# Re-interleaving the drain of the last two token blocks across the scalar, tensor and vector engine streams

A Trainium2 kernel in raw Bass, reviewed for correctness before it was run.

## The reference

~~~python
import numpy as np
import jax
import jax.numpy as jnp
def _softmax(x, axis=-1):
    return jax.nn.softmax(x, axis=axis)
def _gelu(x):
    return jax.nn.gelu(x, approximate=True)
def _silu(x):
    return jax.nn.silu(x)
def _sigmoid(x):
    return jax.nn.sigmoid(x)
def _layernorm(x, axis=-1, eps=1e-05):
    m = jnp.mean(x, axis=axis, keepdims=True)
    v = jnp.var(x, axis=axis, keepdims=True)
    return (x - m) / jnp.sqrt(v + eps)
def _scatter_add(tgt, idx, src, axis=0):
    return tgt.at[idx].add(src)
def _segment_sum(src, seg, n):
    return jax.ops.segment_sum(src, seg, n)
kernel_name = 'mk_seq_preln_d1_jaxref_r2_c3e78d'
def setup_inputs(seed: int=0):
    np.random.seed(seed)
    _w = jnp.asarray
    def _L0_attn_setup():
        import jax, jax.numpy as jnp
        import numpy as np
        DIM, H, C = (512, 16, 64)
        D = DIM // H
        GATE_HID = 16
        key = jax.random.key(seed)
        ks = jax.random.split(key, 8)
        B, L = (2, 1024)
        def xav(k, fan_in, fan_out):
            return jax.random.normal(k, (fan_in, fan_out), jnp.float32) * np.sqrt(2.0 / (fan_in + fan_out))
        return {'x': jax.random.normal(ks[0], (B, L, DIM), jnp.float32), 'Wq': xav(ks[1], DIM, DIM), 'bq': jnp.zeros((DIM,), jnp.float32), 'Wk': xav(ks[2], DIM, DIM), 'bk': jnp.zeros((DIM,), jnp.float32), 'Wv': xav(ks[3], DIM, DIM), 'bv': jnp.zeros((DIM,), jnp.float32), 'Wg1': xav(ks[4], DIM, GATE_HID), 'bg1': jnp.zeros((GATE_HID,), jnp.float32), 'Wg2': xav(ks[5], GATE_HID, H * D), 'bg2': jnp.zeros((H * D,), jnp.float32)}
    _L0_attn_in = _L0_attn_setup()
    def _L0_ffn_setup():
        import jax, jax.numpy as jnp
        import numpy as np
        B, S, D = (1, 1024, 512)
        E, K, F = (64, 8, 384)
        SF = 384
        C = 256
        ROUTED_SCALE = 1.0
        def _moe_forward(x, router_w, w_gate, w_up, w_down, ws_gate_up, ws_down):
            T = x.shape[0]
            logits = x.astype(jnp.float32) @ router_w.T
            probs = jax.nn.softmax(logits, axis=-1)
            topk_w, topk_ids = jax.lax.top_k(probs, K)
            topk_w = topk_w / jnp.sum(topk_w, axis=-1, keepdims=True)
            topk_w = topk_w.astype(x.dtype)
            N = T * K
            flat_e = topk_ids.reshape(-1)
            flat_w = topk_w.reshape(-1)
            tok = jnp.arange(N) // K
            onehot = flat_e[:, None] == jnp.arange(E)[None, :]
            pos = jnp.cumsum(onehot, axis=0)[jnp.arange(N), flat_e] - 1
            valid = pos < C
            idx = jnp.where(valid, flat_e * C + pos, E * C)
            x_buf = jnp.zeros((E * C + 1, x.shape[1]), x.dtype).at[idx].set(x[tok])
            xb = x_buf[:E * C].reshape(E, C, -1)
            g = jnp.einsum('ecd,edf->ecf', xb, w_gate)
            u = jnp.einsum('ecd,edf->ecf', xb, w_up)
            h = jax.nn.silu(g) * u
            y = jnp.einsum('ecf,efd->ecd', h, w_down).reshape(E * C, -1)
            safe = jnp.where(valid, idx, 0)
            contrib = y[safe] * (flat_w * valid.astype(flat_w.dtype))[:, None]
            routed = jax.ops.segment_sum(contrib, tok, num_segments=T)
            routed = routed * ROUTED_SCALE
            gu = x @ ws_gate_up
            sg, su = (gu[:, :SF], gu[:, SF:])
            shared = jax.nn.silu(sg) * su @ ws_down
            return routed + shared
        key = jax.random.key(seed)
        ks = jax.random.split(key, 7)
        w = 0.02
        return {'hidden_states': jax.random.normal(ks[0], (B, S, D), jnp.float32), 'router_w': jax.random.normal(ks[1], (E, D), jnp.float32) * w, 'w_gate': jax.random.normal(ks[2], (E, D, F), jnp.float32) * w, 'w_up': jax.random.normal(ks[3], (E, D, F), jnp.float32) * w, 'w_down': jax.random.normal(ks[4], (E, F, D), jnp.float32) * w, 'ws_gate_up': jax.random.normal(ks[5], (D, 2 * SF), jnp.float32) * w, 'ws_down': jax.random.normal(ks[6], (SF, D), jnp.float32) * w}
    _L0_ffn_in = _L0_ffn_setup()
    _d = {'L0_attn_x': _L0_attn_in['x'], 'L0_attn_Wq': _L0_attn_in['Wq'], 'L0_attn_bq': _L0_attn_in['bq'], 'L0_attn_Wk': _L0_attn_in['Wk'], 'L0_attn_bk': _L0_attn_in['bk'], 'L0_attn_Wv': _L0_attn_in['Wv'], 'L0_attn_bv': _L0_attn_in['bv'], 'L0_attn_Wg1': _L0_attn_in['Wg1'], 'L0_attn_bg1': _L0_attn_in['bg1'], 'L0_attn_Wg2': _L0_attn_in['Wg2'], 'L0_attn_bg2': _L0_attn_in['bg2'], 'L0_ffn_router_w': _L0_ffn_in['router_w'], 'L0_ffn_w_gate': _L0_ffn_in['w_gate'], 'L0_ffn_w_up': _L0_ffn_in['w_up'], 'L0_ffn_w_down': _L0_ffn_in['w_down'], 'L0_ffn_ws_gate_up': _L0_ffn_in['ws_gate_up'], 'L0_ffn_ws_down': _L0_ffn_in['ws_down']}
    _x0 = _d['L0_attn_x']
    _d['L0_attn_x'] = jax.random.normal(jax.random.fold_in(jax.random.key(seed), 1), (2, 8192, 512), dtype=_x0.dtype)
    del _x0
    return _d
def reference(L0_attn_x, L0_attn_Wq, L0_attn_bq, L0_attn_Wk, L0_attn_bk, L0_attn_Wv, L0_attn_bv, L0_attn_Wg1, L0_attn_bg1, L0_attn_Wg2, L0_attn_bg2, L0_ffn_router_w, L0_ffn_w_gate, L0_ffn_w_up, L0_ffn_w_down, L0_ffn_ws_gate_up, L0_ffn_ws_down):
    def _L0_attn_ref(x, Wq, bq, Wk, bk, Wv, bv, Wg1, bg1, Wg2, bg2):
        import jax, jax.numpy as jnp
        import numpy as np
        DIM, H, C = (512, 16, 64)
        D = DIM // H
        GATE_HID = 16
        B, L, dim = x.shape
        pad = -L % C
        if pad:
            x = jnp.pad(x, ((0, 0), (0, pad), (0, 0)))
        Lp = L + pad
        def proj(W, b):
            return (x @ W + b).reshape(B, Lp, H, D).transpose(0, 2, 1, 3)
        q, k, v = (proj(Wq, bq), proj(Wk, bk), proj(Wv, bv))
        gate = jax.nn.sigmoid(jax.nn.silu(x @ Wg1 + bg1) @ Wg2 + bg2)
        alpha = 0.9 * gate.reshape(B, Lp, H, D).transpose(0, 2, 1, 3) + 0.1
        Nc = Lp // C
        qc = q.reshape(B, H, Nc, C, D)
        kc = k.reshape(B, H, Nc, C, D)
        vc = v.reshape(B, H, Nc, C, D)
        scores = jnp.einsum('bhncd,bhnkd->bhnck', qc, kc) / np.sqrt(D).astype(np.float32)
        causal = jnp.tril(jnp.ones((C, C), bool))
        scores = jnp.where(causal, scores, -jnp.inf)
        intra = jnp.einsum('bhnck,bhnke->bhnce', jax.nn.softmax(scores, axis=-1), vc)
        intra = intra.reshape(B, H, Lp, D)
        def step(S, inp):
            q_t, k_t, v_t, a_t = inp
            inter_t = jnp.einsum('bhd,bhde->bhe', q_t, S)
            S = a_t[..., None] * S + k_t[..., None] * v_t[..., None, :]
            return (S, inter_t)
        xs = tuple((a.transpose(2, 0, 1, 3) for a in (q, k, v, alpha)))
        S0 = jnp.zeros((B, H, D, D), x.dtype)
        _, inter = jax.lax.scan(step, S0, xs)
        inter = inter.transpose(1, 2, 0, 3)
        out = (inter + intra).transpose(0, 2, 1, 3).reshape(B, Lp, dim)
        return out[:, :L]
    def _L0_ffn_ref(hidden_states, router_w, w_gate, w_up, w_down, ws_gate_up, ws_down):
        import jax, jax.numpy as jnp
        import numpy as np
        B, S, D = (1, 1024, 512)
        E, K, F = (64, 8, 384)
        SF = 384
        C = 256
        ROUTED_SCALE = 1.0
        def _moe_forward(x, router_w, w_gate, w_up, w_down, ws_gate_up, ws_down):
            T = x.shape[0]
            logits = x.astype(jnp.float32) @ router_w.T
            probs = jax.nn.softmax(logits, axis=-1)
            topk_w, topk_ids = jax.lax.top_k(probs, K)
            topk_w = topk_w / jnp.sum(topk_w, axis=-1, keepdims=True)
            topk_w = topk_w.astype(x.dtype)
            N = T * K
            flat_e = topk_ids.reshape(-1)
            flat_w = topk_w.reshape(-1)
            tok = jnp.arange(N) // K
            onehot = flat_e[:, None] == jnp.arange(E)[None, :]
            pos = jnp.cumsum(onehot, axis=0)[jnp.arange(N), flat_e] - 1
            valid = pos < C
            idx = jnp.where(valid, flat_e * C + pos, E * C)
            x_buf = jnp.zeros((E * C + 1, x.shape[1]), x.dtype).at[idx].set(x[tok])
            xb = x_buf[:E * C].reshape(E, C, -1)
            g = jnp.einsum('ecd,edf->ecf', xb, w_gate)
            u = jnp.einsum('ecd,edf->ecf', xb, w_up)
            h = jax.nn.silu(g) * u
            y = jnp.einsum('ecf,efd->ecd', h, w_down).reshape(E * C, -1)
            safe = jnp.where(valid, idx, 0)
            contrib = y[safe] * (flat_w * valid.astype(flat_w.dtype))[:, None]
            routed = jax.ops.segment_sum(contrib, tok, num_segments=T)
            routed = routed * ROUTED_SCALE
            gu = x @ ws_gate_up
            sg, su = (gu[:, :SF], gu[:, SF:])
            shared = jax.nn.silu(sg) * su @ ws_down
            return routed + shared
        b, s, d = hidden_states.shape
        x = hidden_states.reshape(-1, d)
        out = _moe_forward(x, router_w, w_gate, w_up, w_down, ws_gate_up, ws_down)
        return out.reshape(b, s, d)
    x = L0_attn_x
    x = x + _L0_attn_ref(_layernorm(x, axis=-1), L0_attn_Wq, L0_attn_bq, L0_attn_Wk, L0_attn_bk, L0_attn_Wv, L0_attn_bv, L0_attn_Wg1, L0_attn_bg1, L0_attn_Wg2, L0_attn_bg2)
    x = x + _L0_ffn_ref(_layernorm(x, axis=-1), L0_ffn_router_w, L0_ffn_w_gate, L0_ffn_w_up, L0_ffn_w_down, L0_ffn_ws_gate_up, L0_ffn_ws_down)
    return x
_drawn_inputs = setup_inputs
def setup_inputs(seed=0):
    import zlib
    import numpy as np
    out = dict(_drawn_inputs(seed))
    spreads = {'L0_attn_bq': (0.0, 0.1),
     'L0_attn_bk': (0.0, 0.1),
     'L0_attn_bv': (0.0, 0.1),
     'L0_attn_bg1': (0.0, 0.8),
     'L0_attn_bg2': (0.0, 0.1)}
    factors = {'L0_ffn_router_w': 8.0,
     'L0_ffn_w_gate': 8.0,
     'L0_ffn_w_up': 8.0,
     'L0_ffn_w_down': 8.0,
     'L0_ffn_ws_gate_up': 8.0,
     'L0_ffn_ws_down': 8.0}
    for name, (base, spread) in spreads.items():
        noise = np.random.default_rng([zlib.crc32(name.encode()), seed]).standard_normal(out[name].shape)
        drawn = base * np.exp(spread * noise) if base else spread * noise
        out[name] = jnp.asarray(drawn.astype(out[name].dtype))
    for name, factor in factors.items():
        out[name] = (out[name] * factor).astype(out[name].dtype)
    return out
~~~

## The kernel before

This version passed the check below.

Parts that the change does not touch are left out, as marked.

~~~python
import math
from contextlib import ExitStack
import concourse.bass as bass
from concourse import mybir
ACT = mybir.ActivationFunctionType
ALU = mybir.AluOpType
AX = mybir.AxisListType
f32, f32r, bf16, i32 = mybir.dt.float32, mybir.dt.float32r, mybir.dt.bfloat16, mybir.dt.int32
P = 128
DIM = 512
KC = DIM // P
H, D = 16, 32
C = 64
HC = C // 2
GH = 16
COPIES = (0, 32, 64)
GP = 128
BATCH, LEN = 2, 8192
NTOK = BATCH * LEN
TB = 256
NT = TB // P
NS = TB // HC
PAD = HC + 1
NCH = TB // C
NBLK = NTOK // TB
E, TOPK, CAP = 64, 8, 256
F = 384
FC = F // P
SLOTS = E * CAP
ST = CAP // P
ROW = DIM + E
EPS = 1e-5
SCALE = 1.0 / math.sqrt(D)
NEG = -3.0e38
NOWHERE = 32768
GB = 4
WPART = KC * F
WCOLS = 3 * WPART
AHEAD = 4
EARLY = (slice(0, AHEAD + 1), slice(AHEAD + 1, E))
PIECES = ([slice(i * WPART // 2, (i + 1) * WPART // 2) for i in range(4)]
          + [slice(2 * WPART + i * DIM, 2 * WPART + (i + 1) * DIM) for i in range(FC)])
JOBS = {
# ... lines 44 to 46 left out
ORDER = list(JOBS)
# ... lines 48 to 73 left out
def layer_kernel(nc, x, Wq, bq, Wk, bk, Wv, bv, Wg1, bg1, Wg2, bg2, router_w, w_gate, w_up, w_down,
# ... lines 75 to 78 left out
    norm_dram = nc.dram_tensor("norm_rows", (NTOK, ROW), f32, kind="Internal").ap()
    norm_rows = norm_dram.rearrange("(n t p) d -> n p t d", t=NT, p=P)
    counts_dram = nc.dram_tensor("token_counts", (E * NBLK, TB), bf16, kind="Internal").ap()
    ends_dram = nc.dram_tensor("block_ends", (E, NBLK), f32, kind="Internal").ap()
    with nc.allow_non_contiguous_dma(reason="small weights and per-row pieces"):
        phase_tokens(nc, x_rows, Wq, bq, Wk, bk, Wv, bv, Wg1, bg1, Wg2, bg2, router_w,
                     ws_gate_up, ws_down, out_rows, norm_rows, counts_dram, ends_dram)
# ... lines 86 to 88 left out
def phase_tokens(nc, x_rows, Wq, bq, Wk, bk, Wv, bv, Wg1, bg1, Wg2, bg2, router_w, ws_gate_up,
                 ws_down, out_rows, norm_rows, counts_dram, ends_dram):
    ctx = ExitStack()
    with ctx:
        def sb(name, shape, dt=f32):
            return ctx.enter_context(nc.sbuf_tensor(name, shape, dt))
        def sem(name):
            return ctx.enter_context(nc.semaphore(name))
# ... lines 97 to 118 left out
        X = [sb(f"X{i}", [P, NT, DIM]) for i in range(2)]
# ... lines 120 to 124 left out
        XN = sb("XN", [P, NT, DIM])
        XT = [sb(f"XT{i}", [P, KC, TB], f32r) for i in "hl"]
        XB = [sb(f"XB{i}", [P, KC, TB], f32r) for i in "hl"]
# ... lines 128 to 131 left out
        AL = sb("AL", [P, KC, NS * PAD])
        PV = sb("PV", [P, KC * NS, HC // 2])
        RI = sb("RI", [P, KC, TB])
        r_mid = sb("r_mid", [P, KC * NCH])
        QT = [sb(f"QT{i}", [P, KC, TB]) for i in range(2)]
        KT = [sb(f"KT{i}", [P, KC, TB]) for i in range(2)]
        QD = sb("QD", [P, KC, TB])
        KD = RI
        FS = [sb(f"FS{i}", [P, KC, NCH, 2]) for i in range(2)]
        FX = [sb(f"FX{i}", [P, KC, NCH - 1]) for i in range(2)]
        V = sb("V", [P, NT, DIM])
        KTok = sb("KTok", [P, NT, DIM])
        S = sb("S", [P, KC, D])
        U = sb("U", [P, KC, D])
        R = sb("R", [P, NCH, KC, D])
        MX = [sb(f"MX{i}", [P, 8]) for i in range(2)]
        PR = [sb(f"PR{i}", [P, 8, C]) for i in range(2)]
        SU = [sb(f"SU{i}", [P, 8]) for i in range(2)]
        RU = [sb(f"RU{i}", [P, 8]) for i in range(2)]
        AM = [sb(f"AM{i}", [P, 4, P]) for i in range(2)]
        WT = [sb(f"WT{i}", [P, 4, P]) for i in range(2)]
# ... lines 153 to 158 left out
        XR = sb("XR", [P, NT, ROW])
        LT = sb("LT", [2 * E, TB])
        LG = sb("LG", [P, NT, E])
        rmx = sb("rmx", [P, NT])
        PB = sb("PB", [P, NT, E])
# ... lines 164 to 166 left out
        RP = sb("RP", [P, NT, E])
        M = sb("M", [P, NT, E], bf16)
        PW = sb("PW", [P, NT, E])
        CT = [sb(f"CT{i}", [E, TB], bf16) for i in range(2)]
        ends = sb("ends", [E, NBLK + 1])
        TG = sb("TG", [P, TB])
        WG = sb("WG", [P, TB])
        HT = [sb(f"HT{i}", [P, FC, TB], f32r) for i in "hl"]
        bank = [ctx.enter_context(nc.psum_tensor(f"bank{i}", [P, 512], f32)) for i in range(GB)]
        sa = ctx.enter_context(nc.psum_tensor("sa", [P, 2, 512], f32))
        pt_bank = ctx.enter_context(nc.psum_tensor("pt_bank", [P, 512], f32))
        ot_bank = ctx.enter_context(nc.psum_tensor("ot_bank", [P, 512], f32))
# ... lines 179 to 266 left out
        READ = {"DK": (dk_used, 0), "G1": (g1_tanh, 1),
# ... lines 268 to 273 left out
        XT_BANK = (sa[:, 0, :], pt_bank[:, :])
        S_COLS, A_COLS = slice(0, 4 * C), slice(4 * C, 8 * C)
        COUNTS = ot_bank[0:E, 2 * P:2 * P + TB]
# ... lines 277 to 293 left out
        WEIGHT_DMAS = 5 + 3 * len(COPIES)
# ... lines 295 to 448 left out
        def _(act):
# ... lines 450 to 490 left out
            def ktok_evac(t, k):
                act.wait_ge(ktok_filled.sem, t.value(ktok_filled, k))
                act.wait_ge(dk_filled.sem, t.value(dk_filled, back=1))
                nc.scalar.activation(KTok[:, k, :], bank_of(f"KTok{k}")[:, :], ACT.Copy,
                                     scale=math.sqrt(D)).then_inc(ktok_ready.sem, 1)
            def exp(t, u):
                b = u % 2
                act.wait_ge(max_ready.sem, t.value(max_ready, u))
# ... lines 499 to 551 left out
            def step(t):
# ... lines 553 to 556 left out
                ot(t, 0)
                exp(t, 2)
                ot(t, 1)
                exp(t, 3)
                ot(t, 2)
                k_evac(n, 0)
# ... lines 563 to 575 left out
                xt_evac(m, 0)
                hidden_high(t, 1)
                xt_evac(m, 1)
                gu(t, 2)
                exp(n, 0)
                gate1(m)
                hidden_high(t, 2)
                q_evac(m, 0)
                s1_high(m)
                exp(n, 1)
                gate2(m, 0)
            normalise(Turn(0, 0))
            xt_evac(Turn(0, 0), 0)
            xt_evac(Turn(0, 0), 1)
            gate1(Turn(0, 0))
            q_evac(Turn(0, 0), 0)
            s1_high(Turn(0, 0))
            gate2(Turn(0, 0), 0)
            gate2(Turn(0, 0), 1)
            alpha(Turn(0, 0))
            k_evac(Turn(0, 0), 0)
            k_evac(Turn(0, 0), 1)
            q_evac(Turn(0, 0), 1)
            ktok_evac(Turn(0, 0), 0)
            ktok_evac(Turn(0, 0), 1)
            normalise(Turn(0, 1))
            xt_evac(Turn(0, 1), 0)
            xt_evac(Turn(0, 1), 1)
            exp(Turn(0, 0), 0)
            gate1(Turn(0, 1))
            q_evac(Turn(0, 1), 0)
            s1_high(Turn(0, 1))
            exp(Turn(0, 0), 1)
            gate2(Turn(0, 1), 0)
            with act.Fori(0, 31) as pair:
                for odd in range(2):
                    step(Turn(pair, odd))
            gate2(Turn(0, 63), 1)
            alpha(Turn(0, 63))
            ot(Turn(0, 62), 0)
            exp(Turn(0, 62), 2)
            ot(Turn(0, 62), 1)
            exp(Turn(0, 62), 3)
            ot(Turn(0, 62), 2)
            k_evac(Turn(0, 63), 0)
            k_evac(Turn(0, 63), 1)
            ot(Turn(0, 62), 3)
            q_evac(Turn(0, 63), 1)
            x2t(Turn(0, 62), 0)
            x2t(Turn(0, 62), 1)
            lt(Turn(0, 62))
            gu(Turn(0, 62), 0)
            ktok_evac(Turn(0, 63), 0)
            ktok_evac(Turn(0, 63), 1)
            router_exp(Turn(0, 62))
            hidden_high(Turn(0, 62), 0)
            gu(Turn(0, 62), 1)
            hidden_high(Turn(0, 62), 1)
            gu(Turn(0, 62), 2)
            exp(Turn(0, 63), 0)
            hidden_high(Turn(0, 62), 2)
            exp(Turn(0, 63), 1)
            ot(Turn(0, 63), 0)
            exp(Turn(0, 63), 2)
            ot(Turn(0, 63), 1)
            exp(Turn(0, 63), 3)
            ot(Turn(0, 63), 2)
            ot(Turn(0, 63), 3)
            x2t(Turn(0, 63), 0)
            x2t(Turn(0, 63), 1)
            lt(Turn(0, 63))
            gu(Turn(0, 63), 0)
            router_exp(Turn(0, 63))
            hidden_high(Turn(0, 63), 0)
            gu(Turn(0, 63), 1)
            hidden_high(Turn(0, 63), 1)
            gu(Turn(0, 63), 2)
            hidden_high(Turn(0, 63), 2)
        @block.tensor
        def _(pe):
            seen = []
            def take(job, t):
                for name, at in jobs_back(job):
                    if t.next(at).exists:
                        ev, k = READ[name]
                        pe.wait_ge(ev.sem, t.next(at).value(ev, k))
                        break
                return bank_of(job)
            def split_product(out, stationary, moving, first=True, last=True):
                (sh, sl), (mh, ml) = stationary, moving
                nc.tensor.matmul(out, sh, mh, start=first, stop=False)
                nc.tensor.matmul(out, sh, ml, start=False, stop=False)
                return nc.tensor.matmul(out, sl, mh, start=False, stop=last)
            def both(pair, *at):
                return [p[at] for p in pair]
            ALL = slice(None)
            def xt(t, k):
                b = XT_BANK[k]
                pe.wait_ge(xn_ready.sem, t.value(xn_ready))
                if k == 0:
                    pe.wait_ge(a_masked.sem, t.next(-1).value(a_masked, 0))
                for a in range(2):
                    for tile in range(NT):
                        last = nc.tensor.transpose(b[:, a * TB + tile * P:a * TB + (tile + 1) * P],
                                                   XN[:, tile, (2 * k + a) * P:(2 * k + a + 1) * P], ident[:, :])
                last.then_inc(xt_filled.sem, 1)
            def gate1(t):
                b = take("G1", t)
                pe.wait_ge(xl_ready.sem, t.value(xl_ready))
                for c in range(KC):
                    last = split_product(b[0:GP, 0:TB], both(wg1, ALL, c, ALL), both(XT, ALL, c, ALL), c == 0, c == KC - 1)
                last.then_inc(g1_filled.sem, 1)
            def gate2(t, k):
                b = take("G2a" if k == 0 else "G2b", t)
                pe.wait_ge(s1_ready.sem, t.value(s1_ready))
                for a in range(2):
                    m = 2 * k + a
                    last = nc.tensor.matmul(b[:, a * TB:(a + 1) * TB], wg2[:, m * P:(m + 1) * P], sg[:, :], start=True, stop=True)
                last.then_inc(g2_filled.sem, 1)
            def project(t, k, w, filled, names, parts=(0, 1)):
                b = take(names[k], t) if 0 in parts else bank_of(names[k])
                for a in parts:
                    m = 2 * k + a
                    for c in range(KC):
                        last = split_product(b[:, a * TB:(a + 1) * TB], both(w, ALL, c, slice(m * P, (m + 1) * P)),
                                             both(XT, ALL, c, ALL), c == 0, c == KC - 1)
                if 1 in parts:
                    last.then_inc(filled.sem, 1)
# ... lines 704 to 716 left out
            def state_updates(t, odd):
# ... lines 718 to 733 left out
                last.then_inc(dk_filled.sem, 1)
            def scores(t, u):
                tile, half = divmod(u, 2)
                q, k, qd, kd = QT[t.buf], KT[t.buf], QD, KD
# ... lines 738 to 771 left out
                inter((2, 3)).then_inc(scored.sem, 1)
            def turn_probs(t, u):
                pe.wait_ge(p_ready.sem, t.value(p_ready, u))
                pe.wait_ge(w_ready.sem, t.value(w_ready, u - 1) if u else t.value(w_ready, back=1))
# ... lines 776 to 780 left out
                last.then_inc(pt_filled.sem, 1)
            def outputs(t, u):
                tile, half = divmod(u, 2)
                pe.wait_ge(w_ready.sem, t.value(w_ready, u))
# ... lines 785 to 812 left out
                intra(1).then_inc(ot_filled.sem, 1)
            def turn_out(t, tile):
                b = take(f"ATr{tile}", t)
                pe.wait_ge(ot_evac.sem, t.value(ot_evac, 2 * tile + 1))
# ... lines 817 to 857 left out
            def gate_up(t, m):
# ... lines 859 to 864 left out
                last.then_inc(gu_filled.sem, 1)
            def down(t, tile, parts=range(FC)):
                b = take(f"DN{tile}", t) if 0 in parts else bank_of(f"DN{tile}")
                for m in parts:
# ... lines 869 to 881 left out
            def step(t):
                n = t.next()
                m = t.next(2)
                scores(t, 3)
                project(n, 0, wk, k_filled, ("Ka", "Kb"), parts=(0,))
                outputs(t, 1)
                project(n, 0, wk, k_filled, ("Ka", "Kb"), parts=(1,))
                turn_probs(t, 2)
                turn_out(t, 0)
                project(n, 1, wk, k_filled, ("Ka", "Kb"), parts=(0,))
                project(n, 1, wq, q_filled, ("Qa", "Qb"), parts=(0,))
                outputs(t, 2)
                turn_probs(t, 3)
                project(n, 1, wk, k_filled, ("Ka", "Kb"), parts=(1,))
                outputs(t, 3)
                values(n, 0, chunks=(0,))
                turn_out(t, 1)
                project(n, 1, wq, q_filled, ("Qa", "Qb"), parts=(1,))
                values(n, 1, chunks=(0, 1))
# ... lines 901 to 909 left out
                turn_logits(t)
                scores(n, 0)
                ktok(n, 0)
                ktok(n, 1)
# ... lines 914 to 919 left out
                gate_up(t, 2)
                scores(n, 1)
                gate1(m)
                project(m, 0, wq, q_filled, ("Qa", "Qb"))
                down(t, 0, (0, 1))
                turn_probs(n, 0)
                scores(n, 2)
                gate2(m, 0)
                gate2(m, 1)
                down(t, 0, (2,))
                outputs(n, 0)
                down(t, 1, (0, 1))
                down(t, 1, (2,))
                turn_probs(n, 1)
            xt(Turn(0, 0), 0)
            xt(Turn(0, 0), 1)
# ... lines 936 to 944 left out
            project(Turn(0, 0), 1, wq, q_filled, ("Qa", "Qb"), parts=(1,))
            values(Turn(0, 0), 1, chunks=(0, 1))
            values(Turn(0, 0), 0, chunks=(1, 2))
            values(Turn(0, 0), 1, chunks=(2,))
            values(Turn(0, 0), 0, chunks=(3,))
            values(Turn(0, 0), 1, chunks=(3,))
            scores(Turn(0, 0), 0)
            ktok(Turn(0, 0), 0)
            ktok(Turn(0, 0), 1)
            state_updates(Turn(0, 0), 0)
            xt(Turn(0, 1), 0)
            xt(Turn(0, 1), 1)
            state_updates(Turn(0, 0), 1)
            scores(Turn(0, 0), 1)
            gate1(Turn(0, 1))
            project(Turn(0, 1), 0, wq, q_filled, ("Qa", "Qb"))
            turn_probs(Turn(0, 0), 0)
            scores(Turn(0, 0), 2)
            gate2(Turn(0, 1), 0)
            gate2(Turn(0, 1), 1)
            outputs(Turn(0, 0), 0)
            turn_probs(Turn(0, 0), 1)
            with nc.Fori(0, 24, 8, engines=[pe.engine], hint_back_edge=True) as pair:
                for odd in range(16):
                    step(Turn(pair, odd))
            for odd in range(48, 62):
                step(Turn(0, odd))
            scores(Turn(0, 62), 3)
            project(Turn(0, 63), 0, wk, k_filled, ("Ka", "Kb"), parts=(0,))
            outputs(Turn(0, 62), 1)
            project(Turn(0, 63), 0, wk, k_filled, ("Ka", "Kb"), parts=(1,))
            turn_probs(Turn(0, 62), 2)
            turn_out(Turn(0, 62), 0)
            project(Turn(0, 63), 1, wk, k_filled, ("Ka", "Kb"), parts=(0,))
            project(Turn(0, 63), 1, wq, q_filled, ("Qa", "Qb"), parts=(0,))
            outputs(Turn(0, 62), 2)
            turn_probs(Turn(0, 62), 3)
            project(Turn(0, 63), 1, wk, k_filled, ("Ka", "Kb"), parts=(1,))
            outputs(Turn(0, 62), 3)
            values(Turn(0, 63), 0, chunks=(0,))
            turn_out(Turn(0, 62), 1)
            project(Turn(0, 63), 1, wq, q_filled, ("Qa", "Qb"), parts=(1,))
            values(Turn(0, 63), 1, chunks=(0, 1))
            values(Turn(0, 63), 0, chunks=(1, 2))
            x2t(Turn(0, 62), 0)
            x2t(Turn(0, 62), 1)
            values(Turn(0, 63), 1, chunks=(2,))
            values(Turn(0, 63), 0, chunks=(3,))
            values(Turn(0, 63), 1, chunks=(3,))
            router_high(Turn(0, 62))
            router_low(Turn(0, 62))
            gate_up(Turn(0, 62), 0)
            turn_logits(Turn(0, 62))
            scores(Turn(0, 63), 0)
            ktok(Turn(0, 63), 0)
            ktok(Turn(0, 63), 1)
            gate_up(Turn(0, 62), 1)
            state_updates(Turn(0, 63), 0)
            state_updates(Turn(0, 63), 1)
            positions(Turn(0, 62))
            gate_up(Turn(0, 62), 2)
            scores(Turn(0, 63), 1)
            down(Turn(0, 62), 0, (0, 1))
            turn_probs(Turn(0, 63), 0)
            scores(Turn(0, 63), 2)
            down(Turn(0, 62), 0, (2,))
            outputs(Turn(0, 63), 0)
            down(Turn(0, 62), 1, (0, 1))
            down(Turn(0, 62), 1, (2,))
            turn_probs(Turn(0, 63), 1)
            scores(Turn(0, 63), 3)
            outputs(Turn(0, 63), 1)
            turn_probs(Turn(0, 63), 2)
            turn_out(Turn(0, 63), 0)
            outputs(Turn(0, 63), 2)
            turn_probs(Turn(0, 63), 3)
            outputs(Turn(0, 63), 3)
            turn_out(Turn(0, 63), 1)
            x2t(Turn(0, 63), 0)
            x2t(Turn(0, 63), 1)
            router_high(Turn(0, 63))
            router_low(Turn(0, 63))
            gate_up(Turn(0, 63), 0)
            turn_logits(Turn(0, 63))
            gate_up(Turn(0, 63), 1)
            positions(Turn(0, 63))
            gate_up(Turn(0, 63), 2)
            down(Turn(0, 63), 0, (0, 1))
            down(Turn(0, 63), 0, (2,))
            down(Turn(0, 63), 1, (0, 1))
            down(Turn(0, 63), 1, (2,))
        @block.vector
        def _(dve):
            LINKS = 34
            links = [0, None]
            def link(ins):
                ins.then_inc(dve_chain, 1)
                links[0] += 1
                t = links[1]
                dve.wait_ge(dve_chain, links[0] if t is None else t.pair * (2 * LINKS) + (START + t.odd * LINKS + links[0]))
            v = nc.vector
            def bc(ap, n):
                return ap.unsqueeze(2).to_broadcast([ap.shape[0], ap.shape[1], n])
            def mid(ap, n):
                return ap.unsqueeze(1).to_broadcast([ap.shape[0], n, ap.shape[1]])
            def segs(ap):
                return ap.rearrange("p c (s t) -> p (c s) t", t=HC)
            def norm1(t):
                dve.wait_ge(x_loaded.sem, t.value(x_loaded))
                for k in range(NT):
                    ins = v.bn_stats(st1[:, k, :], X[t.buf][:, k, :])
                link(ins)
                apart(dve, dve_apart)
                for k in range(NT):
                    ins = v.bn_aggr(mv1[:, k, :], st1[:, k, :])
                link(ins)
                v.tensor_scalar(ve1[:, :], mv1[:, :, 1], EPS, None, ALU.add).then_inc(var1_ready.sem, 1)
            def shift1(t):
                dve.wait_ge(rstd1_ready.sem, t.value(rstd1_ready))
                dve.wait_ge(xn_ready.sem, t.value(xn_ready, back=1))
                v.scalar_tensor_tensor(sh1[:, :], mv1[:, :, 0], -1.0, rs1[:, :], ALU.mult, ALU.mult).then_inc(shift1_ready.sem, 1)
            running = AL[:, :, :].rearrange("p c (s t) -> p (c s) t", t=PAD)
            def silu1(t):
                dve.wait_ge(g1_tanh.sem, t.value(g1_tanh))
                dve.wait_ge(s1h_ready.sem, t.value(s1h_ready, back=1))
                dve.wait_ge(qd_ready.sem, t.value(qd_ready, back=1))
                link(v.memset(running[:, :, 0:1], 0.0))
                v.scalar_tensor_tensor(s1[:, :], t1[:, :], 1.0, z1[:, :], ALU.add, ALU.mult).then_inc(s1_made.sem, 1)
            def s1_low(t):
                dve.wait_ge(s1h_ready.sem, t.value(s1h_ready))
                v.tensor_tensor(sg[32:64, :], s1[32:64, :], sg[32:64, :].bitcast(f32), ALU.subtract).then_inc(s1_ready.sem, 1)
            def decays(t):
                dve.wait_ge(al_ready.sem, t.value(al_ready))
                for m in range(KC):
                    ins = v.tensor_tensor_scan(AL[:, m, :], AL[:, m, :], seg_start[:, :], 0.0, ALU.mult, ALU.add)
                link(ins)
            def products(t):
# ... lines 1082 to 1099 left out
            def state(t, chunks):
                dve.wait_ge(dk_filled.sem, t.value(dk_filled))
                dve.wait_ge(ot_filled.sem, t.value(ot_filled, back=1))
                for c in chunks:
# ... lines 1104 to 1113 left out
                    else:
                        link(ins)
                        v.tensor_tensor(R[:, c + 1, :, :], U[:, :, :], bc(FX[t.buf][:, :, c], D),
                                        ALU.mult).then_inc(r_ready.sem, 1)
            def scores_part(t, u):
                b = u % 2
                dve.wait_ge(scored.sem, t.value(scored, u))
# ... lines 1121 to 1127 left out
                v.tensor_reduce(MX[b][:, :], PR[b][:, :, :], AX.X, ALU.max, negate=True).then_inc(max_ready.sem, 1)
            def decay_part(t, u):
                b = u % 2
                dve.wait_ge(scored.sem, t.value(scored, u))
                later = decay_mask[:, 0:C].unsqueeze(1).unsqueeze(1).to_broadcast([P, 2, 4, C])
                v.tensor_tensor(AM[b][:, :, :].rearrange("p n (x k) -> p x n k", x=2),
                                sa[:, :, A_COLS].rearrange("p x (n k) -> p x n k", k=C), later,
                                ALU.mult).then_inc(a_masked.sem, 1)
            def softmax_b(t, u):
                b = u % 2
                dve.wait_ge(exped.sem, t.value(exped, u))
                link(v.reciprocal(RU[b][:, :], SU[b][:, :]))
                v.tensor_tensor(PR[b][:, :, :], PR[b][:, :, :], bc(RU[b][:, :], C), ALU.mult).then_inc(p_ready.sem, 1)
            def weights(t, u):
                dve.wait_ge(pt_filled.sem, t.value(pt_filled, u))
                dve.wait_ge(a_masked.sem, t.value(a_masked, u))
# ... lines 1144 to 1147 left out
                v.tensor_tensor(WT[u % 2][:, :, :], pt_bank[:, :].rearrange("p (n k) -> p n k", k=P), AM[u % 2][:, :, :],
                                ALU.add).then_inc(w_ready.sem, 1)
            def residual(t, k):
                dve.wait_ge(at_filled.sem, t.value(at_filled, k))
                if k == 0:
                    dve.wait_ge(out_stored.sem, t.value(out_stored, back=1))
                v.tensor_tensor(X2[:, k, :], bank_of(f"ATr{k}")[:, :], X[t.buf][:, k, :], ALU.add).then_inc(x2_ready.sem, 1)
            def variance2(t, k):
                dve.wait_ge(x2_ready.sem, t.value(x2_ready, k))
                link(v.bn_stats(st2[:, k, :], X2[:, k, :]))
# ... lines 1158 to 1211 left out
            def hidden(t, m):
# ... lines 1213 to 1216 left out
                v.scalar_tensor_tensor(WG[:, :], WG[:, :], 0.5, b[:, TB:2 * TB], ALU.mult, ALU.mult).then_inc(gu_ready.sem, 1)
            def hidden_low(t, m):
                dve.wait_ge(hh_ready.sem, t.value(hh_ready, m))
                dve.wait_ge(gu_ready.sem, t.value(gu_ready, m))
                if m == 0:
                    dve.wait_ge(dn_filled.sem, t.value(dn_filled, back=1))
                v.tensor_tensor(HT[1][:, m, :], WG[:, :], HT[0][:, m, :].bitcast(f32), ALU.subtract).then_inc(hl_ready.sem, 1)
            def total(t, k):
                dve.wait_ge(dn_filled.sem, t.value(dn_filled, k))
                v.tensor_tensor(X2[:, k, :], bank_of(f"DN{k}")[:, :], X2[:, k, :], ALU.add).then_inc(out_ready.sem, 1)
# ... lines 1227 to 1243 left out
            def step(t):
                n = t.next()
                m = t.next(2)
                softmax_b(t, 2)
                products(n)
                decay_part(t, 3)
                weights(t, 2)
                residual(t, 0)
                softmax_b(t, 3)
                inverse(n, 0)
                weights(t, 3)
                inverse(n, 1)
                variance2(t, 0)
                residual(t, 1)
                variance2(t, 1)
                norm2(t, 0)
                norm2(t, 1)
# ... lines 1261 to 1267 left out
                shift1(m)
                scores_part(n, 0)
                decay_part(n, 0)
                route_b(t)
                hidden_low(t, 0)
                hidden(t, 1)
                xt_low(m, 0)
                state(n, (0, 1))
                xt_low(m, 1)
                route_rows(t)
                scores_part(n, 1)
                hidden_low(t, 1)
                hidden(t, 2)
                state(n, (2,))
                silu1(m)
                softmax_b(n, 0)
                decay_part(n, 1)
                state(n, (3,))
                hidden_low(t, 2)
                s1_low(m)
                route_c(t)
                weights(n, 0)
                scores_part(n, 2)
                decay_part(n, 2)
                total(t, 0)
                softmax_b(n, 1)
                decays(m)
                weights(n, 1)
                total(t, 1)
                scores_part(n, 3)
            norm1(Turn(0, 0))
            shift1(Turn(0, 0))
# ... lines 1300 to 1309 left out
            norm1(Turn(0, 1))
            shift1(Turn(0, 1))
            scores_part(Turn(0, 0), 0)
            decay_part(Turn(0, 0), 0)
            xt_low(Turn(0, 1), 0)
            state(Turn(0, 0), (0, 1))
            xt_low(Turn(0, 1), 1)
            scores_part(Turn(0, 0), 1)
            state(Turn(0, 0), (2,))
            silu1(Turn(0, 1))
            softmax_b(Turn(0, 0), 0)
            decay_part(Turn(0, 0), 1)
            state(Turn(0, 0), (3,))
            s1_low(Turn(0, 1))
            weights(Turn(0, 0), 0)
            scores_part(Turn(0, 0), 2)
            decay_part(Turn(0, 0), 2)
            softmax_b(Turn(0, 0), 1)
            decays(Turn(0, 1))
            weights(Turn(0, 0), 1)
            scores_part(Turn(0, 0), 3)
            START = links[0]
            with nc.Fori(0, 31, engines=[dve.engine], hint_back_edge=True) as pair:
                for odd in range(2):
                    links[0], links[1] = 0, Turn(pair, odd)
                    step(Turn(pair, odd))
                    assert links[0] == LINKS, links[0]
            links[0], links[1] = START + 62 * LINKS, None
            softmax_b(Turn(0, 62), 2)
            products(Turn(0, 63))
            decay_part(Turn(0, 62), 3)
            weights(Turn(0, 62), 2)
            residual(Turn(0, 62), 0)
            softmax_b(Turn(0, 62), 3)
            inverse(Turn(0, 63), 0)
            weights(Turn(0, 62), 3)
            inverse(Turn(0, 63), 1)
            variance2(Turn(0, 62), 0)
            residual(Turn(0, 62), 1)
            variance2(Turn(0, 62), 1)
            norm2(Turn(0, 62), 0)
            norm2(Turn(0, 62), 1)
            x2t_low(Turn(0, 62), 0)
            x2t_low(Turn(0, 62), 1)
            values(Turn(0, 63), 0)
            values(Turn(0, 63), 1)
            route_a(Turn(0, 62))
            hidden(Turn(0, 62), 0)
            scores_part(Turn(0, 63), 0)
            decay_part(Turn(0, 63), 0)
            route_b(Turn(0, 62))
            hidden_low(Turn(0, 62), 0)
            hidden(Turn(0, 62), 1)
            state(Turn(0, 63), (0, 1))
            route_rows(Turn(0, 62))
            scores_part(Turn(0, 63), 1)
            hidden_low(Turn(0, 62), 1)
            hidden(Turn(0, 62), 2)
            state(Turn(0, 63), (2,))
            softmax_b(Turn(0, 63), 0)
            decay_part(Turn(0, 63), 1)
            state(Turn(0, 63), (3,))
            hidden_low(Turn(0, 62), 2)
            route_c(Turn(0, 62))
            weights(Turn(0, 63), 0)
            scores_part(Turn(0, 63), 2)
            decay_part(Turn(0, 63), 2)
            total(Turn(0, 62), 0)
            softmax_b(Turn(0, 63), 1)
            weights(Turn(0, 63), 1)
            total(Turn(0, 62), 1)
            scores_part(Turn(0, 63), 3)
            softmax_b(Turn(0, 63), 2)
            decay_part(Turn(0, 63), 3)
            weights(Turn(0, 63), 2)
            residual(Turn(0, 63), 0)
            softmax_b(Turn(0, 63), 3)
            weights(Turn(0, 63), 3)
            variance2(Turn(0, 63), 0)
            residual(Turn(0, 63), 1)
            variance2(Turn(0, 63), 1)
            norm2(Turn(0, 63), 0)
            norm2(Turn(0, 63), 1)
            x2t_low(Turn(0, 63), 0)
            x2t_low(Turn(0, 63), 1)
            route_a(Turn(0, 63))
            hidden(Turn(0, 63), 0)
            route_b(Turn(0, 63))
            hidden_low(Turn(0, 63), 0)
            hidden(Turn(0, 63), 1)
            route_rows(Turn(0, 63))
            hidden_low(Turn(0, 63), 1)
            hidden(Turn(0, 63), 2)
            hidden_low(Turn(0, 63), 2)
            route_c(Turn(0, 63))
            total(Turn(0, 63), 0)
            total(Turn(0, 63), 1)
def phase_experts(nc, w_gate, w_up, w_down, out_flat, norm_dram, counts_dram, ends_dram):
    ctx = ExitStack()
    with ctx:
        def sb(name, shape, dt=f32):
            return ctx.enter_context(nc.sbuf_tensor(name, shape, dt))
        def sem(name):
            return ctx.enter_context(nc.semaphore(name))
        ident = sb("ident2", [P, P])
        tokens = sb("tokens", [P, E + AHEAD, ST], i32)
        ENDS = sb("ENDS", [P, E, NBLK])
        PAST = sb("PAST", [P, E, NBLK], bf16)
        slot_no = sb("slot_no", [P, ST])
        first_row = sb("first_row", [P, E + AHEAD])
        blocks = sb("blocks", [P, E + AHEAD, ST])
        count_rows = sb("count_rows", [P, E + AHEAD, ST], i32)
        first_token = sb("first_token", [P, E + AHEAD, ST])
        count_at = [sb(f"count_at{i}", [P, ST], i32) for i in range(2)]
        CR = [sb(f"CR{i}", [P, ST, TB], bf16) for i in range(2)]
        BELOW = sb("BELOW", [P, ST, TB], bf16)
        in_block = sb("in_block", [P, ST])
        WS = [sb(f"WS{i}", [P, WCOLS]) for i in range(2)]
        WH = [sb(f"WH{i}", [P, WCOLS], f32r) for i in range(2)]
        WL = [sb(f"WL{i}", [P, WCOLS], f32r) for i in range(2)]
        XG = [sb(f"XG{i}", [P, ST, ROW + 1]) for i in range(2)]
        XH = [sb(f"XH{i}", [P, KC, CAP], f32r) for i in range(2)]
        XL = [sb(f"XL{i}", [P, KC, CAP], f32r) for i in range(2)]
        row_at = [sb(f"row_at{i}", [P, ST], i32) for i in range(2)]
        sum_at = [sb(f"sum_at{i}", [P, ST], i32) for i in range(2)]
        WC = [sb(f"WC{i}", [P, ST]) for i in range(2)]
        OG = [sb(f"OG{i}", [P, ST, DIM]) for i in range(2)]
        TG = sb("TGe", [P, CAP])
        WG = sb("WGe", [P, CAP])
        HF = sb("HF", [P, FC, CAP])
        HH = sb("HH", [P, FC, CAP], f32r)
        HL = sb("HL", [P, FC, CAP], f32r)
        bank = [ctx.enter_context(nc.psum_tensor(f"ebank{i}", [P, 512], f32)) for i in range(7)]
        TURN, HID, DOWN = (0, 1), (2, 3, 4), (5, 6)
        primed = []
        def event(name, n=1, ahead=1):
            primed.append(Event(sem(name), n, ahead * n))
            return primed[-1]
        ident_made = sem("ident_made")
        ends_in = [sem(f"ends_in{i}") for i in range(2)]
        slots_numbered = sem("slots_numbered")
# ... lines 1451 to 1678 left out
        def _(dve):
# ... lines 1680 to 1725 left out
            def xl(t):
                for k in range(ST):
                    dve.wait_ge(xh_ready.sem, t.value(xh_ready, k))
                    part = slice(k * P, (k + 1) * P)
                    v.tensor_tensor(XL[t.buf][:, :, part], bank[TURN[k]][:, :].rearrange("p (c s) -> p c s", c=KC),
                                    XH[t.buf][:, :, part].bitcast(f32), ALU.subtract).then_inc(xl_ready.sem, 1)
            def hidden_low(t, m):
                dve.wait_ge(hh_ready.sem, t.value(hh_ready, m))
                if m == 0:
# ... lines 1735 to 1745 left out
            with dve.Fori(0, E // 2) as pair:
                for odd in range(2):
                    t = Turn(pair, odd)
                    for m in range(FC):
# ... lines 1750 to 1757 left out
                        if m < 2:
                            split_low(t.next(), 2 * m)
                        hidden_low(t, m)
                        if m < 2:
                            split_low(t.next(), 2 * m + 1)
# ... lines 1763 to 1767 left out
_INS = ['L0_attn_x', 'L0_attn_Wq', 'L0_attn_bq', 'L0_attn_Wk', 'L0_attn_bk', 'L0_attn_Wv', 'L0_attn_bv',
        'L0_attn_Wg1', 'L0_attn_bg1', 'L0_attn_Wg2', 'L0_attn_bg2', 'L0_ffn_router_w', 'L0_ffn_w_gate',
        'L0_ffn_w_up', 'L0_ffn_w_down', 'L0_ffn_ws_gate_up', 'L0_ffn_ws_down']
def kernel(**inputs):
# ... lines 1772 to 1777 left out
    for name in _INS:
        a = _np.ascontiguousarray(inputs[name])
        arrays[f"in_{name}_dram"] = a
        args.append(nc.dram_tensor(f"in_{name}_dram", a.shape, _mybir.dt.from_np(a.dtype), kind="ExternalInput").ap())
    out = nc.dram_tensor("out_0_dram", (BATCH, LEN, DIM), _mybir.dt.float32, kind="ExternalOutput").ap()
# ... lines 1783 to 1786 left out
~~~

## The change

The token phase is software-pipelined, and after the loop turns 62 and 63 are drained by hand-written instruction sequences. The change overlaps the attention tail of turn 63 with the shared-expert tail of turn 62. Score, softmax, probability-turn and output steps of the last block move up between the `down` products and the `total` additions. The three engine streams are reordered together so that the tensor engine has less idle time at the end, and the arithmetic is unchanged.

~~~diff
--- before.py
+++ after.py
@@ -634,12 +634,12 @@
             gu(Turn(0, 62), 2)
             exp(Turn(0, 63), 0)
             hidden_high(Turn(0, 62), 2)
             exp(Turn(0, 63), 1)
+            exp(Turn(0, 63), 2)
             ot(Turn(0, 63), 0)
-            exp(Turn(0, 63), 2)
+            exp(Turn(0, 63), 3)
             ot(Turn(0, 63), 1)
-            exp(Turn(0, 63), 3)
             ot(Turn(0, 63), 2)
             ot(Turn(0, 63), 3)
             x2t(Turn(0, 63), 0)
             x2t(Turn(0, 63), 1)
@@ -1003,21 +1003,21 @@
             state_updates(Turn(0, 63), 1)
             positions(Turn(0, 62))
             gate_up(Turn(0, 62), 2)
             scores(Turn(0, 63), 1)
-            down(Turn(0, 62), 0, (0, 1))
             turn_probs(Turn(0, 63), 0)
             scores(Turn(0, 63), 2)
+            down(Turn(0, 62), 0, (0, 1))
+            outputs(Turn(0, 63), 0)
+            scores(Turn(0, 63), 3)
+            turn_probs(Turn(0, 63), 1)
             down(Turn(0, 62), 0, (2,))
-            outputs(Turn(0, 63), 0)
+            outputs(Turn(0, 63), 1)
+            turn_out(Turn(0, 63), 0)
             down(Turn(0, 62), 1, (0, 1))
+            turn_probs(Turn(0, 63), 2)
+            outputs(Turn(0, 63), 2)
             down(Turn(0, 62), 1, (2,))
-            turn_probs(Turn(0, 63), 1)
-            scores(Turn(0, 63), 3)
-            outputs(Turn(0, 63), 1)
-            turn_probs(Turn(0, 63), 2)
-            turn_out(Turn(0, 63), 0)
-            outputs(Turn(0, 63), 2)
             turn_probs(Turn(0, 63), 3)
             outputs(Turn(0, 63), 3)
             turn_out(Turn(0, 63), 1)
             x2t(Turn(0, 63), 0)
@@ -1368,25 +1368,25 @@
             state(Turn(0, 63), (2,))
             softmax_b(Turn(0, 63), 0)
             decay_part(Turn(0, 63), 1)
             state(Turn(0, 63), (3,))
-            hidden_low(Turn(0, 62), 2)
             route_c(Turn(0, 62))
             weights(Turn(0, 63), 0)
             scores_part(Turn(0, 63), 2)
             decay_part(Turn(0, 63), 2)
-            total(Turn(0, 62), 0)
+            hidden_low(Turn(0, 62), 2)
             softmax_b(Turn(0, 63), 1)
             weights(Turn(0, 63), 1)
+            scores_part(Turn(0, 63), 3)
+            decay_part(Turn(0, 63), 3)
+            total(Turn(0, 62), 0)
+            softmax_b(Turn(0, 63), 2)
+            residual(Turn(0, 63), 0)
+            weights(Turn(0, 63), 2)
+            softmax_b(Turn(0, 63), 3)
+            variance2(Turn(0, 63), 0)
             total(Turn(0, 62), 1)
-            scores_part(Turn(0, 63), 3)
-            softmax_b(Turn(0, 63), 2)
-            decay_part(Turn(0, 63), 3)
-            weights(Turn(0, 63), 2)
-            residual(Turn(0, 63), 0)
-            softmax_b(Turn(0, 63), 3)
             weights(Turn(0, 63), 3)
-            variance2(Turn(0, 63), 0)
             residual(Turn(0, 63), 1)
             variance2(Turn(0, 63), 1)
             norm2(Turn(0, 63), 0)
             norm2(Turn(0, 63), 1)
~~~

## The check

The check is the build for the chip, then a run in the instruction-level simulator with its race detector on. The run must end, and the outputs must be finite and agree with the reference within bounds. The ways it can end:

A. it passes
B. a data race: two accesses to the same memory (SBUF, PSUM or DRAM) that nothing orders, a PSUM bank conflict among them
C. a semaphore race: a wait that different increments can meet, or an increment or clear that is not ordered with a wait and can change what the wait sees
D. deadlock or hang: instructions wait on each other for ever, whether the build finds the cycle, the simulator stops, or the run times out
E. NaN or inf turns up in an output or on the way
F. wrong values: finite, but they differ from the reference by more than the check allows
G. a read of memory that was never written or still holds another tile's data, or an access out of bounds
H. the build refuses the kernel: no space, an operand or instruction that the hardware rules do not allow, or a check of the builder such as low-precision accumulation
I. the chip stops the program with an error

## The review, before the run

Only the drain code changes. The loops, shapes, dtypes and formulas stay the same. The risk lies in cross-engine order for turns 62 and 63, because each engine runs its list strictly in the written order.

**X2 and `out_stored` (least trust).** `X2[:, k, :]` has no `t.buf` index, so it is a single buffer. `residual(t, k)` writes it, `total(t, k)` adds into it in place and increments `out_ready`, and the store to `out_rows` reads it. The guard on reuse is in `residual`:

`if k == 0: dve.wait_ge(out_stored.sem, t.value(out_stored, back=1))`

The wait is taken only at `k == 0`, so it must cover both tiles of the previous turn; otherwise `residual(t, 1)` would overwrite a tile still being stored. The default index of `value` is the last increment of a turn. `gate1` uses `t.value(xl_ready)` for both `xt_low` halves, and `turn_probs` uses `t.value(w_ready, back=1)` for the fourth `weights` of the previous turn. So `residual(Turn(0, 63), 0)` waits until the whole output of turn 62 is stored. That store needs both `total(62, 0)` and `total(62, 1)`.

The old vector order was `total(62,0)`, `softmax_b(63,1)`, `weights(63,1)`, `total(62,1)`, …, `residual(63,0)`. Both totals came first.

The new order is `total(62,0)`, `softmax_b(63,2)`, `residual(63,0)`, `weights(63,2)`, `softmax_b(63,3)`, `variance2(63,0)`, `total(62,1)`. Only one of the two `out_ready` increments of turn 62 exists when `residual(63,0)` waits. The other comes from an instruction four calls later on the same engine. The vector engine therefore waits on itself through the store queue.

The tensor engine cannot break this. It reaches `outputs(63,2)`, which waits for `w_ready` of `weights(63,2)`, queued behind the blocked residual. `down(62,1,(2,))` comes after that in its list, so `dn_filled` for DN1 of turn 62 never arrives either. Moving `total` alone would not be enough: `total(62,1)` placed before `residual(63,0)` would also need `down(62,1,(2,))` ahead of `outputs(63,2)`.

**Everything before that point.**
- Tensor `scores(63,3)` comes before `turn_probs(63,1)`. Vector `decay_part(63,2)` comes before `softmax_b(63,1)`, so the `sa` banks can be released in time.
- `hidden_low(62,2)` comes before `softmax_b(63,1)`. `down(62,0,(2,))` follows `turn_probs(63,1)`, so there is no cycle.
- Scalar `exp(63,2)` before `ot(63,0)` needs `scores_part(63,2)`, which precedes it without needing `ot`. `exp(63,3)` needs `scores_part(63,3)`, which follows `weights(63,1)`. `outputs(63,1)` then gets `w_ready`, and `turn_out(63,0)` gets `ot_evac` from `ot(63,1)`.
- `PR`, `SU` and `MX` index by `u % 2`. `scores_part(63,3)` follows `softmax_b(63,1)` and the `pt_filled` wait in `weights(63,1)`, so buffer 1 is free.
- `AM[1]` is rewritten by `decay_part(63,3)` after `weights(63,1)` has read it.
- `dve_chain` counts: in the tail `links[1]` is `None`, and `link` counts in program order, so reordering keeps the values consistent.
- Per-event increments stay in index order: `dn_filled` 0 then 1, `w_ready` 0 to 3, `x2_ready` 0 then 1.

**Bank rotation.** `turn_out(63,0)` now precedes `down(62,1,…)`, against the usual DN1-then-ATr0 order. `JOBS` is not shown. If those jobs share a bank, `take` would wait on `total(62,1)` and close a second cycle. With separate banks it is harmless.

**Numerics and uninitialised reads.** Nothing changes in the operands, so wrong values would need a missed wait, and none was removed.

Chances: A 5%, B 3%, C 2%, D 87%, E 0.5%, F 1%, G 0.5%, H 0.5%, I 0.5%.

Forecast: D.

## The result

The version deadlocked.

~~~text
DeadlockException: Deadlock detected!
simulate(): machine quiescent with 8 timeline(s) still parked — deadlock:
  core 0 I-1021: parked on SemWait { wait: SyncWait { sync_type: semaphore, id: 158, ant_name: Some("ot_filled"), wait_mode: sem_ge_imm, wait_value: Some(259), wait_reg: None }, receive_overhead_ns: 4 }
  core 0 I-154: parked on SemWait { wait: SyncWait { sync_type: semaphore, id: 184, ant_name: Some("out_ready"), wait_mode: sem_ge_imm, wait_value: Some(128), wait_reg: None }, receive_overhead_ns: 0 }
  core 0 I-26092: parked on SemWait { wait: SyncWait { sync_type: semaphore, id: 156, ant_name: Some("w_ready"), wait_mode: sem_ge_imm, wait_value: Some(259), wait_reg: None }, receive_overhead_ns: 12 }
  core 0 I-27394: parked on SemWait { wait: SyncWait { sync_type: semaphore, id: 116, ant_name: Some("out_stored"), wait_mode: sem_ge_imm, wait_value: Some(1024), wait_reg: None }, receive_overhead_ns: 7 }
  core 0 I-27397: parked on DeviceAcquire { device: Engine { engine: DVE, component: WAIT_STAGE }, role: OTHER, parts: DeviceParts { mask: 65535, mode: 0 } }
  core 0 I-27500: parked on DeviceAcquire { device: Engine { engine: Pool, component: WAIT_STAGE }, role: OTHER, parts: DeviceParts { mask: 65535, mode: 0 } }
  core 0 I-452: parked on SemWait { wait: SyncWait { sync_type: semaphore, id: 162, ant_name: Some("var2_ready"), wait_mode: sem_ge_imm, wait_value: Some(129), wait_reg: None }, receive_overhead_ns: 35 }
  core 0 I-454: parked on DeviceAcquire { device: Engine { engine: Pool, component: WAIT_STAGE }, role: OTHER, parts: DeviceParts { mask: 65535, mode: 0 } }
  Core 0: DVE waits for SP, SP waits for DVE.
  The program has branches, so an instruction said to be still to come may never run.
  Core 0: DVE is stuck at I-27394 (TensorTensor, kernel.py:1154): out_stored (Sem116) is 1008 and must be >= 1024. SP I-154 (DMACopy, kernel.py:323) would add 16, but SP is stuck at it; 1 more instruction would add to it.
  Core 0: SP is stuck at I-154 (DMACopy, kernel.py:323): out_ready (Sem184) is 127 and must be >= 128. DVE I-27411 (TensorTensor, kernel.py:1226) would add 1, but comes 9 instructions after I-27394, where DVE is stuck; 2 more instructions would add to it.
  Core 0: PE is stuck at I-26092 (EventSemaphore, just before kernel.py:797): w_ready (Sem156) is 258 and must be >= 259. DVE I-27398 (TensorTensor, kernel.py:1148) would add 1, but comes 2 instructions after I-27394, where DVE is stuck; 1 more instruction would add to it.
[cut]
~~~

## The repair

A later version passed the same check. Against the failing version:

~~~diff
--- before.py
+++ after.py
@@ -631,20 +631,20 @@
             hidden_high(Turn(0, 62), 0)
             gu(Turn(0, 62), 1)
             hidden_high(Turn(0, 62), 1)
             gu(Turn(0, 62), 2)
             exp(Turn(0, 63), 0)
             hidden_high(Turn(0, 62), 2)
             exp(Turn(0, 63), 1)
             exp(Turn(0, 63), 2)
             ot(Turn(0, 63), 0)
+            ot(Turn(0, 63), 1)
             exp(Turn(0, 63), 3)
-            ot(Turn(0, 63), 1)
             ot(Turn(0, 63), 2)
             ot(Turn(0, 63), 3)
             x2t(Turn(0, 63), 0)
             x2t(Turn(0, 63), 1)
             lt(Turn(0, 63))
             gu(Turn(0, 63), 0)
             router_exp(Turn(0, 63))
             hidden_high(Turn(0, 63), 0)
             gu(Turn(0, 63), 1)
@@ -1001,28 +1001,28 @@
             gate_up(Turn(0, 62), 1)
             state_updates(Turn(0, 63), 0)
             state_updates(Turn(0, 63), 1)
             positions(Turn(0, 62))
             gate_up(Turn(0, 62), 2)
             scores(Turn(0, 63), 1)
             turn_probs(Turn(0, 63), 0)
             scores(Turn(0, 63), 2)
             down(Turn(0, 62), 0, (0, 1))
+            down(Turn(0, 62), 0, (2,))
+            down(Turn(0, 62), 1, (0, 1))
+            down(Turn(0, 62), 1, (2,))
             outputs(Turn(0, 63), 0)
             scores(Turn(0, 63), 3)
             turn_probs(Turn(0, 63), 1)
-            down(Turn(0, 62), 0, (2,))
             outputs(Turn(0, 63), 1)
+            turn_probs(Turn(0, 63), 2)
             turn_out(Turn(0, 63), 0)
-            down(Turn(0, 62), 1, (0, 1))
-            turn_probs(Turn(0, 63), 2)
             outputs(Turn(0, 63), 2)
-            down(Turn(0, 62), 1, (2,))
             turn_probs(Turn(0, 63), 3)
             outputs(Turn(0, 63), 3)
             turn_out(Turn(0, 63), 1)
             x2t(Turn(0, 63), 0)
             x2t(Turn(0, 63), 1)
             router_high(Turn(0, 63))
             router_low(Turn(0, 63))
             gate_up(Turn(0, 63), 0)
             turn_logits(Turn(0, 63))
@@ -1356,42 +1356,42 @@
             route_a(Turn(0, 62))
             hidden(Turn(0, 62), 0)
             scores_part(Turn(0, 63), 0)
             decay_part(Turn(0, 63), 0)
             route_b(Turn(0, 62))
             hidden_low(Turn(0, 62), 0)
             hidden(Turn(0, 62), 1)
             state(Turn(0, 63), (0, 1))
             route_rows(Turn(0, 62))
-            scores_part(Turn(0, 63), 1)
             hidden_low(Turn(0, 62), 1)
             hidden(Turn(0, 62), 2)
-            state(Turn(0, 63), (2,))
+            scores_part(Turn(0, 63), 1)
+            decay_part(Turn(0, 63), 1)
             softmax_b(Turn(0, 63), 0)
-            decay_part(Turn(0, 63), 1)
-            state(Turn(0, 63), (3,))
             route_c(Turn(0, 62))
             weights(Turn(0, 63), 0)
+            hidden_low(Turn(0, 62), 2)
             scores_part(Turn(0, 63), 2)
             decay_part(Turn(0, 63), 2)
-            hidden_low(Turn(0, 62), 2)
+            state(Turn(0, 63), (2,))
+            state(Turn(0, 63), (3,))
             softmax_b(Turn(0, 63), 1)
+            total(Turn(0, 62), 0)
             weights(Turn(0, 63), 1)
+            total(Turn(0, 62), 1)
             scores_part(Turn(0, 63), 3)
+            softmax_b(Turn(0, 63), 2)
             decay_part(Turn(0, 63), 3)
-            total(Turn(0, 62), 0)
-            softmax_b(Turn(0, 63), 2)
+            weights(Turn(0, 63), 2)
             residual(Turn(0, 63), 0)
-            weights(Turn(0, 63), 2)
             softmax_b(Turn(0, 63), 3)
+            weights(Turn(0, 63), 3)
             variance2(Turn(0, 63), 0)
-            total(Turn(0, 62), 1)
-            weights(Turn(0, 63), 3)
             residual(Turn(0, 63), 1)
             variance2(Turn(0, 63), 1)
             norm2(Turn(0, 63), 0)
             norm2(Turn(0, 63), 1)
             x2t_low(Turn(0, 63), 0)
             x2t_low(Turn(0, 63), 1)
             route_a(Turn(0, 63))
             hidden(Turn(0, 63), 0)
             route_b(Turn(0, 63))
~~~

## Which parts matter

Each of these was run through the same check:

- the repair without its part at lines 640 to 641 (from `exp(Turn(0, 63), 3)`) of the failing version: passed the check
- the repair without its part at lines 1013 to 1019 (from `down(Turn(0, 62), 0, (2,))`) of the failing version: failed with a data race ("PsumBankConflict: PSUM bank conflict (core 0): PE WRITE(bank2) and the earlier DVE READ(bank2) both use PSUM bank 2, partitions 0-31, and nothing orders them: the earlier instruction is DVE instruction #5983 and engine PE is only synchronized with DVE instructions through #5982. Two engines may not access one 2048-byte PSUM bank within the same 32-partition quadrant at the same time, reads included and whether or not their bytes overlap (here partitions 0-127 on DVE and 0-127 on PE): the bank is one single-ported RAM per partition and the hardware does n")
- only the part of the repair at lines 640 to 641 (from `exp(Turn(0, 63), 3)`) of the failing version: deadlocked, as before
- only the part of the repair at lines 1013 to 1019 (from `down(Turn(0, 62), 0, (2,))`) of the failing version: deadlocked, as before
- only the part of the repair at lines 1365 to 1388 (from `scores_part(Turn(0, 63), 1)`) of the failing version: deadlocked, as before
- the repair without its part at lines 1010 to 1010 (from `outputs(Turn(0, 63), 0)`) of the failing version: deadlocked, as before

## Why

The fault is in the vector engine's drain list. The failing version issues, in this order: `total(Turn(0, 62), 0)`, `softmax_b(Turn(0, 63), 2)`, `residual(Turn(0, 63), 0)`, `weights(Turn(0, 63), 2)`, `softmax_b(Turn(0, 63), 3)`, `variance2(Turn(0, 63), 0)`, `total(Turn(0, 62), 1)`.

`X2` is one buffer for all turns. `residual` guards its reuse at `k == 0` with `dve.wait_ge(out_stored.sem, t.value(out_stored, back=1))`. For turn 63 this waits for the store of turn 62.

That store needs both `total` calls of turn 62, because only `total` shows `.then_inc(out_ready.sem, 1)`. The second one stands four calls behind the waiting `residual` on the same engine.

The message agrees. DVE is stuck at kernel.py:1154 (`residual`) with `out_stored` at 1008 against 1024, one 16-count store short. SP is stuck at that DMA with `out_ready` at 127 against 128. The missing count is at kernel.py:1226 (`total`), "9 instructions after I-27394". Two counts per turn plus a head start of 2 give 2 + 124 + 1 = 127. The priming code of this phase is left out, so the head start is inferred. The tool states the cycle: "DVE waits for SP, SP waits for DVE."

PE is stuck behind it. Its list has `outputs(Turn(0, 63), 2)`, then `down(Turn(0, 62), 1, (2,))`. With the same head start of one turn, 4 + 252 + 2 = 258 counts of `w_ready` are present. The 259th comes from `weights(Turn(0, 63), 2)`, queued behind `residual`.

**The repair.** Placing `total(Turn(0, 62), 1)` ahead of `residual(Turn(0, 63), 0)`, where `total(Turn(0, 62), 0)` already stood, breaks the DVE–SP cycle. Together with the move of the `down` calls this is a cure, since the store's counts can then arrive first.

The part at 1365 to 1388 alone still deadlocked. Reading its list, `total(Turn(0, 62), 1)` now stands ahead of `scores_part(Turn(0, 63), 3)` and `softmax_b(Turn(0, 63), 2)`. In the unchanged PE list, `down(Turn(0, 62), 1, (2,))` stands behind `turn_out(Turn(0, 63), 0)` and `turn_probs(Turn(0, 63), 2)`. `turn_probs` needs that `softmax_b`. `turn_out` needs `ot(Turn(0, 63), 1)`, which stands behind `exp(Turn(0, 63), 3)`, and that needs that `scores_part`. So a new cycle forms. Putting the `down` calls before `outputs(Turn(0, 63), 0)` removes it. The stuck instructions of that run are not printed.

The parts at 1010 and 1013 to 1019 are two halves of one move of the `down` calls; the second also moves `turn_probs(Turn(0, 63), 2)` ahead of `turn_out(Turn(0, 63), 0)`. Without 1010, three `down` calls are never issued, hence a deadlock. Without 1013 to 1019 they are issued twice, and the check reports a bank 2 conflict. That conflict probably comes from the duplicates, but `JOBS` is left out, so which call writes bank 2 is not settled. These runs do not test order alone.

The part at 640 to 641 is not needed for the cure: without it the repair passed, and alone it still deadlocked.

Other moves in 1365 to 1388 (`state`, `scores_part(Turn(0, 63), 1)`, `decay_part(Turn(0, 63), 1)`, `hidden_low`) were not separated. By reading, none is on the cycle (not run).

A smaller repair by reading would be to place `residual(Turn(0, 63), 0)` and `variance2(Turn(0, 63), 0)` directly after `total(Turn(0, 62), 1)`, with PE unchanged. `outputs(Turn(0, 63), 2)` then gets its count and `down(Turn(0, 62), 1, (2,))` follows (not run).

## On a chip

A chip would very likely hang too, since the vector engine would wait for a store whose trigger stands behind it in its own in-order queue. This rests on the code's semaphore waits and on the Trainium skill, "Debugging Trainium Hangs", which lists an unsatisfiable set of semaphore waits as a cause of kernel hangs; nothing was run on a chip.

## The review in hindsight

The review was right, in letter and in cause. The deciding step was to note that `X2` has no `t.buf` index, read the `back=1` wait in `residual` as covering both tiles of turn 62, and list the new vector order to find "an instruction four calls later on the same engine". The tool names the same instruction, the same store and the same missing `total`. The review also put PE at `outputs(63,2)`, where the tool found it.

One sentence holds for the move the review names, "Moving `total` alone", because `weights(Turn(0, 63), 2)` then stays behind `residual`; it does not hold for every order in which `residual` is moved as well: "`total(62,1)` placed before `residual(63,0)` would also need `down(62,1,(2,))` ahead of `outputs(63,2)`." For the order the repair uses, with `total(Turn(0, 62), 1)` ahead of `softmax_b(Turn(0, 63), 2)` and `weights(Turn(0, 63), 2)`, the run of 1365 to 1388 alone agrees: it deadlocked. If `total(Turn(0, 62), 1)` stood after `weights(Turn(0, 63), 2)` and `softmax_b(Turn(0, 63), 3)` but before `residual`, `outputs(Turn(0, 63), 2)` would get its `w_ready`. PE could then go on to `down` by itself (by reading, not run).

## What to carry to other kernels

When a software pipeline's drain is reordered by hand, find each buffer that is not doubled per turn. Check on the waiting engine's own list that everything the reuse wait depends on, through the store queue as well, stands ahead of the wait. After moving a producer earlier, check the lists of the engines that feed it: here the vector move alone deadlocked, and it passed together with the tensor engine's part, which moves the `down` calls and `turn_probs(Turn(0, 63), 2)`. A moved call must be deleted and inserted together: the runs with half of that move deadlocked or raced.
